# A change to a kernel

A Trainium2 kernel in Tile for eight cores. Each change is traced through the code before it is run; then its result is given, and at the end why.

## The inputs

From the reference program:

~~~python
kernel_name = 'mk_flamingo_gated_d2_seqx_r8_d5ba0e'
~~~

The reference program's inputs, by name, type and shape, before any split over the cores:

~~~text
x: bfloat16 [32, 64, 512]
ctx_4096: bfloat16 [32, 64, 512]
g_xattn: bfloat16 [2]
g_ffn: bfloat16 [2]
L0_xattn_Wq: bfloat16 [64, 64]
L0_xattn_bq: bfloat16 [64]
L0_xattn_Wk: bfloat16 [64, 64]
L0_xattn_bk: bfloat16 [64]
L0_xattn_Wv: bfloat16 [64, 64]
L0_xattn_bv: bfloat16 [64]
L0_xattn_Wo: bfloat16 [64, 64]
L0_xattn_bo: bfloat16 [64]
L0_ffn_route_w: bfloat16 [8, 512]
L0_ffn_A: bfloat16 [8, 16, 512]
L0_ffn_Bw: bfloat16 [8, 512, 16]
L1_xattn_Wq: bfloat16 [1536, 512]
L1_xattn_Wk: bfloat16 [384, 512]
L1_xattn_Wv: bfloat16 [384, 512]
L1_xattn_Wo: bfloat16 [512, 1536]
L1_ffn_router_w: bfloat16 [512, 16]
L1_ffn_router_b: bfloat16 [16]
L1_ffn_router_bias: bfloat16 [16]
L1_ffn_ew1: bfloat16 [16, 512, 128]
L1_ffn_eb1: bfloat16 [16, 128]
L1_ffn_ew2: bfloat16 [16, 512, 128]
L1_ffn_eb2: bfloat16 [16, 128]
L1_ffn_ew3: bfloat16 [16, 128, 512]
L1_ffn_eb3: bfloat16 [16, 512]
L1_ffn_sw1: bfloat16 [512, 256]
L1_ffn_sb1: bfloat16 [256]
L1_ffn_sw2: bfloat16 [512, 256]
L1_ffn_sb2: bfloat16 [256]
L1_ffn_sw3: bfloat16 [256, 512]
L1_ffn_sb3: bfloat16 [512]
~~~

## The kernel

This version passes the check below.

~~~python
import concourse.bass as bass
import concourse.tile as tile
from concourse import mybir
F = mybir.dt.float32
B = mybir.dt.bfloat16
A = mybir.AluOpType
ACT = mybir.ActivationFunctionType
X = mybir.AxisListType.X
BIG = -1.0e30
NS = 8
def input_shard_spec():
    r = ("core_a", "core_b", "hbm")
    return {"x": (r, None, None), "ctx_4096": (r, None, None)}
def windows(t, p0, p1, start, nblk, blk, width):
    v = t[p0:p1, start:start + width]
    ap = v.ap
    return bass.AP(v.tensor, v.offset, [ap[0], (blk, nblk), (1, width)])
def kernel(tc, ins, outs):
    nc = tc.nc
    V, S, G, T, SP = nc.vector, nc.scalar, nc.gpsimd, nc.tensor, nc.sync
    out = outs[0]
    from contextlib import ExitStack
    with ExitStack() as es:
        cp = es.enter_context(tc.sbuf_pool(name="const", bufs=1))
        wk = es.enter_context(tc.sbuf_pool(name="work", bufs=2))
        ps = es.enter_context(tc.psum_pool(name="ps", bufs=1))
        cur = [0]
        def bank():
            return ps.tile([128, 512], F, name="bank", tag=f"a{cur[0]}", bufs=4)
        def tbank():
            return ps.tile([128, 8, 128], B, name="tbank", tag=f"a{cur[0]}", bufs=4)
        share = {"qT": "kbd", "oT": "qbd", "pexp": "vm", "vT": "kpm", "pT": "kpm", "gb": "md", "x2": "xg", "rd": "ee0", "x3": "ee0", "x3T": "xT0", "vS": "ee1", "on": "ee2"}
        def wt(shape, dt, name, bufs=1):
            return wk.tile(shape, dt, name=name, tag=f"{share.get(name, name)}_{cur[0]}", bufs=bufs)
        with tc.block(schedule_with_timeline_sim=True):
            xb = cp.tile([128, 2, 512], B, name="xb")
            cb = cp.tile([128, 2, 512], B, name="cb")
            x_v = ins["x"].rearrange("(g b) c d -> (b c) g d", b=2)
            c_v = ins["ctx_4096"].rearrange("(g b) c d -> (b c) g d", b=2)
            w0 = cp.tile([64, 4, 64], B, name="w0")
            b0 = cp.tile([4, 64], B, name="b0")
            gts = cp.tile([128, 4], B, name="gts")
            SP.dma_start(out=xb[:], in_=x_v)
            S.dma_start(out=cb[:], in_=c_v)
            SP.dma_start(out=w0[:, 1, :], in_=ins["L0_xattn_Wk"][:, :])
            S.dma_start(out=w0[:, 0, :], in_=ins["L0_xattn_Wq"][:, :])
            SP.dma_start(out=b0[1:2, :], in_=ins["L0_xattn_bk"][:].unsqueeze(0))
            S.dma_start(out=b0[0:1, :], in_=ins["L0_xattn_bq"][:].unsqueeze(0))
            SP.dma_start(out=b0[2:3, :], in_=ins["L0_xattn_bv"][:].unsqueeze(0))
            S.preload_act_table_set("natural_log_exp_and_others")
            SP.dma_start(out=w0[:, 2, :], in_=ins["L0_xattn_Wv"][:, :])
            SP.dma_start(out=w0[:, 3, :], in_=ins["L0_xattn_Wo"][:, :])
            SP.dma_start(out=b0[3:4, :], in_=ins["L0_xattn_bo"][:].unsqueeze(0))
            SP.dma_start(out=gts[:, 0:2], in_=ins["g_xattn"][:].partition_broadcast(128))
            SP.dma_start(out=gts[:, 2:4], in_=ins["g_ffn"][:].partition_broadcast(128))
            rw0 = cp.tile([8, 512], B, name="rw0")
            SP.dma_start(out=rw0[:], in_=ins["L0_ffn_route_w"][:, :])
            bwn = cp.tile([128, 4, 8, 16], B, name="bwn")
            bwl = cp.tile([128, 8, 64], B, name="bwl")
            SP.dma_start(out=bwl[:], in_=ins["L0_ffn_Bw"].rearrange("e (p k) r -> p e (k r)", k=4))
            at = cp.tile([128, 4, 128], B, name="at")
            SP.dma_start_transpose(out=at[:], in_=ins["L0_ffn_A"].rearrange("e r d -> (e r) d"))
            ctxT = cp.tile([128, 4, 256], B, name="ctxT")
            SP.dma_start_transpose(out=ctxT[:], in_=ins["ctx_4096"].rearrange("b c d -> (b c) d"))
            rbias = cp.tile([128, 16], B, name="rbias")
            SP.dma_start(out=rbias[:], in_=ins["L1_ffn_router_bias"][:].partition_broadcast(128))
            rbc = cp.tile([16, 1], B, name="rbc")
            SP.dma_start(out=rbc[:], in_=ins["L1_ffn_router_bias"][:].unsqueeze(1))
            wkT = cp.tile([128, 4, 384], B, name="wkT")
            SP.dma_start_transpose(out=wkT[:], in_=ins["L1_xattn_Wk"][:, :])
            wvT = cp.tile([128, 4, 384], B, name="wvT")
            SP.dma_start_transpose(out=wvT[:], in_=ins["L1_xattn_Wv"][:, :])
            wqT = cp.tile([128, 4, 1536], B, name="wqT", tag="wqT")
            SP.dma_start_transpose(out=wqT[:], in_=ins["L1_xattn_Wq"][:, :])
            woT = cp.tile([128, 12, 512], B, name="woT", tag="woT")
            SP.dma_start_transpose(out=woT[:], in_=ins["L1_xattn_Wo"][:, :])
            rw1 = cp.tile([128, 4, 16], B, name="rw1")
            SP.dma_start(out=rw1[:], in_=ins["L1_ffn_router_w"].rearrange("(p k) e -> p k e", k=4))
            rb = cp.tile([128, 16], B, name="rb")
            SP.dma_start(out=rb[:], in_=ins["L1_ffn_router_b"][:].partition_broadcast(128))
            ebn = cp.tile([18, 2, 128], B, name="ebn")
            for i in (0, 1):
                SP.dma_start(out=ebn[0:16, i, :], in_=ins[f"L1_ffn_eb{i+1}"][:, :])
                SP.dma_start(out=ebn[16:18, i, :], in_=ins[f"L1_ffn_sb{i+1}"][:].rearrange("(a b) -> a b", b=128))
            eb3 = cp.tile([17, 512], B, name="eb3")
            SP.dma_start(out=eb3[0:16, :], in_=ins["L1_ffn_eb3"][:, :])
            SP.dma_start(out=eb3[16:17, :], in_=ins["L1_ffn_sb3"][:].unsqueeze(0))
            sw = [cp.tile([128, 4, 256], B, name=f"sw{i}") for i in (1, 2)]
            for i in (0, 1):
                SP.dma_start(out=sw[i][:], in_=ins[f"L1_ffn_sw{i+1}"].rearrange("(p k) i -> p k i", k=4))
            sw3 = cp.tile([128, 2, 512], B, name="sw3")
            SP.dma_start(out=sw3[:], in_=ins["L1_ffn_sw3"].rearrange("(c p) d -> p c d", p=128))
            ew12 = [cp.tile([128, NS, 4, 128], B, name=f"ew{i+1}") for i in (0, 1)]
            ew3 = cp.tile([128, NS, 512], B, name="ew3")
            def load_expert(e, t1, t2, t3):
                for i, t in ((0, t1), (1, t2)):
                    SP.dma_start(out=t, in_=ins[f"L1_ffn_ew{i+1}"][bass.ds(e, 1)].rearrange("e (p k) i -> p (e k) i", k=4))
                SP.dma_start(out=t3, in_=ins["L1_ffn_ew3"][bass.ds(e, 1)].rearrange("e i d -> i (e d)"))
            ident = cp.tile([128, 128], B, name="ident")
            G.memset(ident[:], 1.0)
            G.affine_select(out=ident[:], in_=ident[:], pattern=[[-1, 128]], compare_op=A.is_equal, fill=0.0, base=0, channel_multiplier=1)
            m32 = cp.tile([32, 47], B, name="m32")
            G.memset(m32[:], 0.0)
            G.affine_select(out=m32[:], in_=m32[:], pattern=[[1, 47]], compare_op=A.is_ge, fill=BIG, base=0, channel_multiplier=-1)
            G.affine_select(out=m32[:], in_=m32[:], pattern=[[-1, 47]], compare_op=A.is_ge, fill=BIG, base=15, channel_multiplier=1)
            zer = cp.tile([128, 128], B, name="zer")
            G.memset(zer[:], 0.0)
            hblk = cp.tile([128, 4, 32], B, name="hblk")
            dblk = cp.tile([128, 4, 8], B, name="dblk")
            G.memset(hblk[:], 0.0)
            G.memset(dblk[:], 0.0)
            mask = cp.tile([128, 47], B, name="mask")
            negi = cp.tile([128, 32], B, name="negi")
            for j in range(4):
                r = slice(32 * j, 32 * j + 32)
                G.memset(hblk[r, j, :], 1.0)
                G.memset(dblk[r, j, :], 1.0)
            hmask = cp.tile([128, 4], F, name="hmask")
            gmask = cp.tile([128, 4], F, name="gmask")
            epsT = cp.tile([128, 1], F, name="epsT")
            def consts():
                V.memset(epsT[:], 1e-5)
                V.tensor_reduce(out=hmask[:], in_=ident[:].rearrange("p (q h d) -> p h q d", q=4, d=8), op=A.add, axis=mybir.AxisListType.XY)
                V.tensor_reduce(out=gmask[:], in_=ident[:].rearrange("p (g r) -> p g r", g=4), op=A.add, axis=X)
                for j in range(4):
                    r = slice(32 * j, 32 * j + 32)
                    V.tensor_copy(out=mask[r, :], in_=m32[:])
                    V.tensor_scalar(out=negi[r, :], in0=ident[r, r], scalar1=-1.0, scalar2=None, op0=A.mult)
            tg = cp.tile([128, 4], F, name="tg")
            w0T = cp.tile([128, 4, 128], B, name="w0T")
            G.memset(w0T[:], 0.0)
            bia = cp.tile([128, 4], F, name="bia")
            bkm = cp.tile([128, 4], F, name="bkm")
            def w0_prep():
                pw, pw2 = bank(), bank()
                for i in (1, 0):
                    for h in range(2):
                        T.matmul(pw[64 * h:64 * h + 64, 64 * i:64 * i + 64], lhsT=w0[:, i, :], rhs=ident[0:64, 0:64], start=True, stop=True, tile_position=(0, 64 * h))
                for h in range(2):
                    r = slice(64 * h, 64 * h + 64)
                    V.tensor_copy(out=w0T[r, 0:2, r], in_=pw[r, 0:128].rearrange("p (a b) -> p a b", a=2))
                for h in range(2):
                    T.matmul(pw2[64 * h:64 * h + 64, 256:260], lhsT=b0[:], rhs=ident[0:4, 0:4], start=True, stop=True, tile_position=(0, 64 * h))
                for i in (2, 3):
                    for h in range(2):
                        T.matmul(pw2[64 * h:64 * h + 64, 64 * i:64 * i + 64], lhsT=w0[:, i, :], rhs=ident[0:64, 0:64], start=True, stop=True, tile_position=(0, 64 * h))
                V.tensor_copy(out=bia[:], in_=pw2[:, 256:260])
                V.tensor_scalar(out=bkm[:], in0=gmask[:], scalar1=bia[:, 1:2], scalar2=None, op0=A.mult)
                for h in range(2):
                    r = slice(64 * h, 64 * h + 64)
                    V.tensor_copy(out=w0T[r, 2:4, r], in_=pw2[r, 128:256].rearrange("p (a b) -> p a b", a=2))
            ebT = cp.tile([128, 2, 18], F, name="ebT")
            hid = cp.tile([128, 4, 4, 128], B, name="hid")
            kT = cp.tile([96, 4, 4, 128], B, name="kT")
            SC = 8.0 ** -0.5
            RS = 96.0 ** -0.5
            mrep = mask[:].unsqueeze(1)
            mine = [cp.tile([128, 512], B, name=f"mine{P}") for P in range(2)]
            tbo = cp.tile([128, 1], F, name="tbo")
            rT = cp.tile([128, 4, 8], B, name="rT")
            bwT = cp.tile([128, 4, 128], B, name="bwT")
            def gate_prep():
                eg = cp.tile([128, 4], F, name="eg")
                V.tensor_scalar(out=eg[:], in0=gts[:], scalar1=20.0, scalar2=-20.0, op0=A.min, op1=A.max)
                S.activation(out=eg[:], in_=eg[:], func=ACT.Exp, scale=2.0)
                V.tensor_scalar(out=eg[:], in0=eg[:], scalar1=1.0, scalar2=None, op0=A.add)
                V.reciprocal(out=eg[:], in_=eg[:])
                V.tensor_scalar(out=tg[:], in0=eg[:], scalar1=-2.0, scalar2=1.0, op0=A.mult, op1=A.add)
                V.tensor_tensor(out=tbo[:], in0=bia[:, 3:4], in1=tg[:, 0:1], op=A.mult)
            def ffn_prep():
                pr = tbank()
                V.tensor_copy(out=bwn[:], in_=bwl[:].rearrange("p e (k r) -> p k e r", k=4))
                for k in range(4):
                    T.transpose(pr[:, 4 + (k // 2), 64 * (k % 2):64 * (k % 2) + 8], rw0[:, 128 * k:128 * k + 128], ident[0:8, 0:8])
                    T.transpose(pr[:, k, :], bwn[:, k, :, :].rearrange("p e r -> p (e r)"), ident[:])
                V.tensor_copy(out=bwT[:].rearrange("p a b -> p (a b)").rearrange("p (o k) -> p k o", k=4), in_=pr[:, 0:4, :])
                for k in range(4):
                    V.tensor_copy(out=rT[:, k, :], in_=pr[:, 4 + (k // 2), 64 * (k % 2):64 * (k % 2) + 8])
            def layernorm(src):
                st = wt([128, 6], F, "st", 2)
                mv = wt([128, 2], F, "mv", 2)
                rs = wt([128, 1], F, "rs", 2)
                xn = wt([128, 512], B, "xn")
                V.bn_stats(out=st[:], in_=src)
                V.bn_aggr(out=mv[:], in_=st[:])
                S.activation(out=rs[:], in_=mv[:, 1:2], func=ACT.Ln, bias=epsT[:])
                S.activation(out=rs[:], in_=rs[:], func=ACT.Exp, scale=-0.5)
                V.tensor_scalar(out=xn[:], in0=src, scalar1=mv[:, 0:1], scalar2=rs[:], op0=A.subtract, op1=A.mult)
                return xn
            def layernorm_v(src):
                st = wt([128, 6], F, "st", 2)
                mv = wt([128, 2], F, "mv", 2)
                hv = wt([128, 1], F, "hv")
                y = wt([128, 2], F, "ny")
                xn = wt([128, 512], B, "xn")
                I = mybir.dt.int32
                V.bn_stats(out=st[:], in_=src)
                V.bn_aggr(out=mv[:], in_=st[:])
                V.tensor_scalar(out=hv[:], in0=mv[:, 1:2], scalar1=1e-5, scalar2=None, op0=A.add)
                V.tensor_scalar(out=y[:, 0:1].bitcast(I), in0=hv[:].bitcast(I), scalar1=1, scalar2=None, op0=A.logical_shift_right)
                V.tensor_scalar(out=y[:, 0:1].bitcast(I), in0=y[:, 0:1].bitcast(I), scalar1=-1, scalar2=0x5F3759DF, op0=A.mult, op1=A.add)
                V.tensor_scalar(out=hv[:], in0=hv[:], scalar1=-0.5, scalar2=None, op0=A.mult)
                for _ in range(4):
                    V.tensor_scalar(out=y[:, 1:2], in0=y[:, 0:1], scalar1=y[:, 0:1], scalar2=hv[:], op0=A.mult, op1=A.mult)
                    V.scalar_tensor_tensor(out=y[:, 0:1], in0=y[:, 1:2], scalar=1.5, in1=y[:, 0:1], op0=A.add, op1=A.mult)
                V.tensor_scalar(out=xn[:], in0=src, scalar1=mv[:, 0:1], scalar2=y[:, 0:1], op0=A.subtract, op1=A.mult)
                return xn
            def l0_attn(P):
                xn0 = xn0s[P]
                x1 = wt([128, 512], F, "x1")
                kp = wt([128, 576], B, "kp")
                vp = wt([128, 576], B, "vp")
                qp = wt([128, 560], B, "qp")
                md = wt([128, 4, 560], B, "md")
                kpm = wt([128, 4, 576], B, "kpm")
                qpm = wt([128, 4, 560], B, "qpm")
                for t in (kp, vp):
                    G.memset(t[:, 0:8], 0.0)
                    G.memset(t[:, 520:576], 0.0)
                G.memset(qp[:, 0:15], 0.0)
                G.memset(qp[:, 527:560], 0.0)
                G.memset(kpm[:, :, 0:8], 0.0)
                G.memset(kpm[:, :, 520:576], 0.0)
                G.memset(md[:, :, 0:15], 0.0)
                G.memset(md[:, :, 527:560], 0.0)
                pk, pv, pq = bank(), bank(), bank()
                T.matmul(pk[:], lhsT=w0T[:, 1, :], rhs=cb[:, P, :], start=True, stop=True)
                for g in range(4):
                    S.activation(out=kpm[:, g, 8:520], in_=pk[:], func=ACT.Identity, bias=bkm[:, g:g + 1], scale=gmask[:, g:g + 1])
                    if g == 1:
                        S.activation(out=kp[:, 8:520], in_=pk[:], func=ACT.Identity, bias=bia[:, 1:2])
                T.matmul(pq[:], lhsT=w0T[:, 0, :], rhs=xn0[:], start=True, stop=True)
                V.tensor_scalar(out=qp[:, 15:527], in0=pq[:], scalar1=bia[:, 0:1], scalar2=SC, op0=A.add, op1=A.mult)
                T.matmul(pv[:], lhsT=w0T[:, 2, :], rhs=cb[:, P, :], start=True, stop=True)
                kbd = wt([128, 18, 4, 32], B, "kbd")
                vm = wt([128, 18, 4, 32], B, "vm")
                qbd = wt([128, 16, 4, 32], B, "qbd")
                for h in range(4):
                    V.tensor_scalar(out=qbd[:, :, h, :], in0=qp[:, 15:527].rearrange("p (a b) -> p a b", b=32), scalar1=hmask[:, h:h + 1], scalar2=None, op0=A.mult)
                S.activation(out=vp[:, 8:520], in_=pv[:], func=ACT.Identity, bias=bia[:, 2:3])
                mx = wt([128, 4, 16], B, "mx")
                def s_stage(g):
                    for u in range(2):
                        sp = bank()
                        T.matmul(sp[:, 0:376], lhsT=ident[:], rhs=mrep.to_broadcast([128, 8, 47]), start=True, stop=False, skip_group_check=True)
                        for i in range(8):
                            ii = 8 * u + i
                            T.matmul(sp[:, 47 * i:47 * i + 47], lhsT=qbd[:, ii, :, :].rearrange("p a b -> p (a b)"),
                                     rhs=kpm[:, g, 32 * ii:32 * ii + 47], start=False, stop=(i == 7), skip_group_check=True)
                        us = slice(8 * u, 8 * u + 8)
                        V.tensor_reduce(out=mx[:, g, us], in_=sp[:, 0:376].rearrange("p (i s) -> p i s", s=47), op=A.max, axis=X)
                        G.tensor_tensor(out=md[:, g, 15 + 256 * u:271 + 256 * u].rearrange("p (a b) -> p a b", b=32), in0=mx[:, g, us].unsqueeze(2).to_broadcast([128, 8, 32]),
                                        in1=negi[:].unsqueeze(1).to_broadcast([128, 8, 32]), op=A.mult)
                def expand_k():
                    for h in range(4):
                        V.tensor_scalar(out=kbd[:, :, h, :], in0=kp[:].rearrange("p (a b) -> p a b", b=32), scalar1=hmask[:, h:h + 1], scalar2=None, op0=A.mult)
                def expand_q(g):
                    V.tensor_scalar(out=qpm[:, g, :], in0=qp[:], scalar1=gmask[:, g:g + 1], scalar2=None, op0=A.mult)
                def expand_v():
                    for h in range(4):
                        V.tensor_scalar(out=vm[:, :, h, :], in0=vp[:].rearrange("p (a b) -> p a b", b=32), scalar1=hmask[:, h:h + 1], scalar2=None, op0=A.mult)
                def t_stage(g):
                    ee = wt([128, 17, 47], B, f"ee{g}")
                    for j0, n in ((0, 8), (8, 9)):
                        st = bank()
                        T.matmul(st[:, 0:47 * n], lhsT=ident[:], rhs=mrep.to_broadcast([128, n, 47]), start=True, stop=False, skip_group_check=True)
                        for i in range(n):
                            j = j0 + i
                            T.matmul(st[:, 47 * i:47 * i + 47], lhsT=kbd[:, j, :, :].rearrange("p a b -> p (a b)"),
                                     rhs=qpm[:, g, 32 * j:32 * j + 47], start=False, stop=False, skip_group_check=True)
                        T.matmul(st[:, 0:47 * n], lhsT=hblk[:].rearrange("p a b -> p (a b)"), rhs=windows(md[:, g, :], 0, 128, 32 * j0, n, 32, 47), start=False, stop=True, skip_group_check=True)
                        S.activation(out=ee[:, j0:j0 + n, :].rearrange("p a b -> p (a b)"), in_=st[:, 0:47 * n], func=ACT.Exp)
                    return ee
                def v_stage(g, ee):
                    r = slice(32 * g, 32 * g + 32)
                    for j in range(17):
                        lo, hi = max(0, 32 * j - 15), min(512, 32 * j + 32)
                        o = 32 * j - 15
                        T.matmul(num[r, lo:hi], lhsT=vT[:, j, r], rhs=ee[:, j, lo - o:hi - o], start=False, stop=(j == 16), skip_group_check=True, tile_position=(0, 32 * g))
                    db = dblk[:].rearrange("p a b -> p (a b)")
                    T.matmul(den[r, :], lhsT=db, rhs=ee[:, 0:16, 15:47], start=True, stop=False, skip_group_check=True, tile_position=(0, 32 * g))
                    T.matmul(den[r, :].rearrange("p (a b) -> p a b", b=32)[:, :, 17:32], lhsT=db, rhs=ee[:, 1:17, 0:15], start=False, stop=True, skip_group_check=True, tile_position=(0, 32 * g))
                yield
                s_stage(0)
                yield
                expand_k()
                expand_q(0)
                s_stage(1)
                yield
                es_ = [t_stage(0)]
                yield
                expand_q(1)
                s_stage(2)
                yield
                es_.append(t_stage(1))
                yield
                expand_q(2)
                s_stage(3)
                yield
                es_.append(t_stage(2))
                yield
                expand_q(3)
                expand_v()
                vT = wt([128, 17, 128], B, "vT")
                for j0, n in ((0, 8), (8, 8), (16, 1)):
                    pt = tbank()
                    for j in range(n):
                        T.transpose(pt[:, j, :], vm[:, j0 + j, :, :].rearrange("p a b -> p (a b)"), ident[:])
                    S.copy(out=vT[:, j0:j0 + n, :], in_=pt[:, 0:n, :])
                yield
                es_.append(t_stage(3))
                xg = wt([128, 512], F, "xg")
                G.tensor_scalar(out=xg[:], in0=xb[:, P, :], scalar1=tbo[:], scalar2=None, op0=A.add)
                yield
                num, den = bank(), bank()
                T.matmul(num[:], lhsT=zer[:], rhs=cb[:, 0, :], start=True, stop=False, skip_group_check=True)
                for g in range(4):
                    v_stage(g, es_[g])
                    yield
                rd = wt([128, 512], F, "rd")
                S.activation(out=rd[:], in_=den[:], func=ACT.Ln)
                S.activation(out=rd[:], in_=rd[:], func=ACT.Exp, scale=-1.0)
                on = wt([128, 512], B, "on")
                V.tensor_tensor(out=on[:], in0=num[:], in1=rd[:], op=A.mult)
                po = bank()
                T.matmul(po[:], lhsT=w0T[:, 3, :], rhs=on[:], start=True, stop=True)
                V.scalar_tensor_tensor(out=x1[:], in0=po[:], scalar=tg[:, 0:1], in1=xg[:], op0=A.mult, op1=A.add)
                return x1
            def l0_ffn(P, x1):
                x2 = wt([128, 512], F, "x2")
                xn1 = layernorm(x1[:])
                pt = tbank()
                for k in range(4):
                    T.transpose(pt[:, k, :], xn1[:, 128 * k:128 * k + 128], ident[:])
                yield
                xT = wt([128, 4, 128], B, "xT0")
                V.tensor_copy(out=xT[:], in_=pt[:, 0:4, :])
                ph = bank()
                for k in range(4):
                    T.matmul(ph[:, 128:136], lhsT=xT[:, k, :], rhs=rT[:, k, :], start=(k == 0), stop=(k == 3))
                ph2 = bank()
                for k in range(4):
                    T.matmul(ph2[:, 0:128], lhsT=xT[:, k, :], rhs=at[:, k, :], start=(k == 0), stop=(k == 3))
                lg = wt([128, 8], F, "lg")
                V.tensor_copy(out=lg[:], in_=ph[:, 128:136])
                m1 = wt([128, 1], F, "m1")
                V.tensor_reduce(out=m1[:], in_=lg[:], op=A.max, axis=X)
                rw = wt([128, 8], F, "rw")
                V.scalar_tensor_tensor(out=rw[:], in0=lg[:], scalar=m1[:], in1=lg[:], op0=A.is_equal, op1=A.mult)
                wh = wt([128, 8, 16], B, "wh")
                V.tensor_tensor(out=wh[:], in0=ph2[:, 0:128].rearrange("p (e r) -> p e r", r=16), in1=rw[:].unsqueeze(2).to_broadcast([128, 8, 16]), op=A.mult)
                yield
                pt2 = tbank()
                T.transpose(pt2[:, 0, :], wh[:].rearrange("p a b -> p (a b)"), ident[:])
                whT = wt([128, 128], B, "whT")
                V.tensor_copy(out=whT[:], in_=pt2[:, 0, :])
                py = bank()
                T.matmul(py[:], lhsT=whT[:], rhs=bwT[:].rearrange("p a b -> p (a b)"), start=True, stop=True)
                V.scalar_tensor_tensor(out=x2[:], in0=py[:], scalar=tg[:, 2:3], in1=x1[:], op0=A.mult, op1=A.add)
                return x2
            def ctx_prep():
                V.tensor_copy(out=hid[:, :, :, 0:64], in_=ctxT[:].rearrange("p k (b s) -> p k b s", b=4))
                for v2 in range(2):
                    pk = bank()
                    for vv in range(2):
                        kv = 2 * v2 + vv
                        for k in range(4):
                            T.matmul(pk[0:96, 256 * vv:256 * vv + 256], lhsT=wkT[:, k, 96 * kv:96 * kv + 96], rhs=ctxT[:, k, :], start=(k == 0), stop=(k == 3))
                    S.copy(out=kT[:, 2 * v2:2 * v2 + 2, :, 0:64], in_=pk[0:96, :].rearrange("p (v b s) -> p v b s", v=2, b=4))
            def l1_attn(P, x2):
                x3 = wt([128, 512], F, "x3")
                xn2 = layernorm(x2[:])
                b0_ = 2 * P
                pt = tbank()
                for k in range(4):
                    T.transpose(pt[:, k, :], xn2[:, 128 * k:128 * k + 128], ident[:])
                V.tensor_copy(out=hid[:, :, b0_:b0_ + 2, 64:128], in_=pt[:, 0:4, :].rearrange("p k (b s) -> p k b s", b=2))
                yield
                lat = hid[:, :, b0_:b0_ + 2, 64:128]
                qT = wt([96, 2, 16, 64], B, "qT")
                vS = wt([128, 2, 384], B, "vS")
                pk = bank()
                for kv in range(4):
                    for k in range(4):
                        T.matmul(pk[0:96, 128 * kv:128 * kv + 128], lhsT=wkT[:, k, 96 * kv:96 * kv + 96], rhs=lat[:, k], start=(k == 0), stop=(k == 3))
                S.copy(out=kT[:, :, b0_:b0_ + 2, 64:128], in_=pk[0:96, :].rearrange("p (v b s) -> p v b s", v=4, b=2))
                for h4 in range(4):
                    pq = bank()
                    for hh in range(4):
                        h = 4 * h4 + hh
                        for k in range(4):
                            T.matmul(pq[0:96, 128 * hh:128 * hh + 128], lhsT=wqT[:, k, 96 * h:96 * h + 96], rhs=lat[:, k], start=(k == 0), stop=(k == 3))
                    (S.copy if h4 % 2 else V.tensor_copy)(out=qT[:, :, 4 * h4:4 * h4 + 4, :].rearrange("p b h q -> p h b q"), in_=pq[0:96, :].rearrange("p (h b q) -> p h b q", h=4, b=2))
                    yield
                for b in range(2):
                    pv = bank()
                    for k in range(4):
                        T.matmul(pv[:, 0:384], lhsT=hid[:, k, b0_ + b, :], rhs=wvT[:, k, :], start=(k == 0), stop=(k == 3))
                    (S.copy if b % 2 else V.tensor_copy)(out=vS[:, b, :], in_=pv[:, 0:384])
                oT = wt([128, 12, 128], B, "oT")
                pexps = wt([128, 2, 8, 128], B, "pexp")
                pTs = wt([128, 2, 8, 128], B, "pT")
                for b in range(2):
                    pexp, pT = pexps[:, b], pTs[:, b]
                    sm = wt([128, 8], F, "sm", 2)
                    nm = wt([128, 8], F, "nm", 2)
                    ri = wt([128, 8], F, "ri", 2)
                    yield
                    for u in range(2):
                        sc = bank()
                        for i in range(4):
                            ii = 4 * u + i
                            kv, hf = ii // 2, ii % 2
                            T.matmul(sc[:, 128 * i:128 * i + 128], lhsT=qT[:, b, 4 * kv + 2 * hf:4 * kv + 2 * hf + 2, :].rearrange("p h q -> p (h q)"),
                                     rhs=kT[:, kv, b0_ + b, :], start=True, stop=True)
                        us = slice(4 * u, 4 * u + 4)
                        V.tensor_reduce(out=nm[:, us], in_=sc[:].rearrange("p (i s) -> p i s", s=128), op=A.max, axis=X)
                        V.tensor_scalar(out=nm[:, us], in0=nm[:, us], scalar1=-RS, scalar2=None, op0=A.mult)
                        for i in range(4):
                            S.activation(out=pexp[:, 4 * u + i, :], in_=sc[:, 128 * i:128 * i + 128], func=ACT.Exp, scale=RS, bias=nm[:, 4 * u + i:4 * u + i + 1], accum_out=sm[:, 4 * u + i:4 * u + i + 1])
                        V.reciprocal(out=ri[:, us], in_=sm[:, us])
                        V.tensor_tensor(out=pexp[:, us, :], in0=pexp[:, us, :], in1=ri[:, us].unsqueeze(2).to_broadcast([128, 4, 128]), op=A.mult)
                    yield
                    pt = tbank()
                    for i in range(8):
                        T.transpose(pt[:, i, :], pexp[:, i, :], ident[:])
                    V.tensor_copy(out=pT, in_=pt[:])
                    segs = ((0, 0, 96, 0), (0, 96, 32, 1), (1, 0, 64, 1), (1, 64, 64, 2), (2, 0, 32, 2), (2, 32, 32, 3), (2, 64, 64, 3))
                    yield
                    for k2 in range(2):
                        po = bank()
                        for kv in (2 * k2, 2 * k2 + 1):
                            pr4 = pT[:, 2 * kv:2 * kv + 2, :].rearrange("p a (g q) -> p (a g) q", g=2)
                            used = [0, 0, 0, 0]
                            for c, p0, n, g in segs:
                                col = 96 * kv + used[g]
                                used[g] += n
                                cc = 3 * (kv - 2 * k2) + c
                                T.matmul(po[p0:p0 + n, 64 * cc:64 * cc + 64], lhsT=vS[:, b, col:col + n], rhs=pr4[:, g, :], start=True, stop=True, tile_position=(0, p0), skip_group_check=True)
                        (S.copy if k2 else V.tensor_copy)(out=oT[:, 6 * k2:6 * k2 + 6, 64 * b:64 * b + 64], in_=po[:, 0:384].rearrange("p (c q) -> p c q", q=64))
                yield
                py = bank()
                for c in range(12):
                    T.matmul(py[:], lhsT=oT[:, c, :], rhs=woT[:, c, :], start=(c == 0), stop=(c == 11))
                V.scalar_tensor_tensor(out=x3[:], in0=py[:], scalar=tg[:, 1:2], in1=x2[:], op0=A.mult, op1=A.add)
                return x3
            perm = cp.tile([18, 18], B, name="perm")
            idx = cp.tile([1, 17], mybir.dt.int32, name="idx")
            def rank_prep():
                tri = cp.tile([16, 16], F, name="tri")
                io = cp.tile([16, 16], F, name="io")
                ic = cp.tile([16, 1], B, name="ic")
                G.memset(tri[:], 1.0)
                G.affine_select(out=tri[:], in_=tri[:], pattern=[[-1, 16]], compare_op=A.is_gt, fill=0.0, base=0, channel_multiplier=1)
                G.iota(io[:], pattern=[[1, 16]], base=0, channel_multiplier=0, allow_small_or_imprecise_dtypes=True)
                G.iota(ic[:], pattern=[[0, 1]], base=0, channel_multiplier=1, allow_small_or_imprecise_dtypes=True)
                rbf = cp.tile([16, 1], F, name="rbf")
                c1 = cp.tile([16, 16], F, name="c1")
                c2 = cp.tile([16, 16], F, name="c2")
                rk = cp.tile([16, 1], F, name="rk")
                V.tensor_copy(out=rbf[:], in_=rbc[:])
                V.tensor_scalar(out=c1[:], in0=rbias[0:16, :], scalar1=rbf[:], scalar2=None, op0=A.is_gt)
                V.scalar_tensor_tensor(out=c2[:], in0=rbias[0:16, :], scalar=rbf[:], in1=tri[:], op0=A.is_equal, op1=A.mult)
                V.tensor_tensor(out=c1[:], in0=c1[:], in1=c2[:], op=A.add)
                V.tensor_reduce(out=rk[:], in_=c1[:], op=A.add, axis=X)
                V.tensor_copy(out=perm[:], in_=ident[0:18, 0:18])
                V.tensor_scalar(out=perm[0:16, 0:16], in0=io[:], scalar1=rk[:], scalar2=None, op0=A.is_equal)
                bf = cp.tile([1, 16], F, name="bf")
                m8 = cp.tile([1, 8], F, name="m8b")
                V.tensor_copy(out=bf[:], in_=rbias[0:1, :])
                V.max(out=m8[:], in_=bf[:])
                V.tensor_scalar(out=m8[:, 1:2], in0=m8[:, 1:2], scalar1=-1.01, scalar2=None, op0=A.add)
                V.tensor_scalar(out=bf[:], in0=bf[:], scalar1=m8[:, 1:2], scalar2=None, op0=A.is_ge)
                cn = cp.tile([1, 1], F, name="cn")
                V.tensor_reduce(out=cn[:], in_=bf[:], op=A.add, axis=X)
                V.tensor_copy(out=idx[:, 16:17], in_=cn[:])
                pi = bank()
                T.matmul(pi[0:1, 0:16], lhsT=ic[:], rhs=perm[0:16, 0:16], start=True, stop=True)
                V.tensor_copy(out=idx[:, 0:16], in_=pi[0:1, 0:16])
                for s in range(NS):
                    e = nc.values_load(idx[0:1, s:s + 1], engines={mybir.EngineType.SP}, min_val=0, max_val=15)
                    load_expert(e, ew12[0][:, s], ew12[1][:, s], ew3[:, s, :])
            def moe_prep():
                pb = bank()
                for i in (0, 1):
                    T.matmul(pb[:, 18 * i:18 * i + 18], lhsT=ebn[:, i, :], rhs=perm[:], start=True, stop=True)
                V.tensor_copy(out=ebT[:], in_=pb[:, 0:36].rearrange("p (a b) -> p a b", a=2))
            def gate_rows(out, lo, n, gT):
                for r in range(n):
                    T.matmul(out[:, 128 * r:128 * r + 128], lhsT=perm[0:16, lo + r:lo + r + 1].to_broadcast([16, 128]), rhs=gT[0:16, :], start=True, stop=True)
            def expert(ph, s1, hh, w1, w2, ei, x3T):
                for a, w in ((0, w1), (1, w2)):
                    for k in range(4):
                        T.matmul(ph[:, 128 * a:128 * a + 128], lhsT=w(k), rhs=x3T[:, k, :], start=(k == 0), stop=(k == 3))
                S.activation(out=s1, in_=ph[:, 0:128], func=ACT.Silu, bias=ebT[:, 0, ei:ei + 1])
                V.scalar_tensor_tensor(out=hh, in0=ph[:, 128:256], scalar=ebT[:, 1, ei:ei + 1], in1=s1, op0=A.add, op1=A.mult)
            engs = (mybir.EngineType.PE, mybir.EngineType.DVE, mybir.EngineType.Activation)
            many = []
            def more_experts(P, x3, x3T, gT):
                if not many:
                    many.append(nc.values_load(idx[0:1, 16:17], engines=set(engs) | {mybir.EngineType.SP}, min_val=0, max_val=16))
                with tc.If(many[0] > NS):
                    acc2 = bank()
                    for s in range(NS, 16):
                        t1 = wt([128, 4, 128], B, "f1")
                        t2 = wt([128, 4, 128], B, "f2")
                        t3 = wt([128, 512], B, "f3")
                        e = nc.values_load(idx[0:1, s:s + 1], engines={mybir.EngineType.SP}, min_val=0, max_val=15)
                        load_expert(e, t1[:], t2[:], t3[:])
                        ph, pg = bank(), bank()
                        gate_rows(pg, s, 1, gT)
                        f4 = wt([128, 128], B, "f4")
                        f5 = wt([128, 128], B, "f5")
                        expert(ph, f4[:], f5[:], lambda k: t1[:, k, :], lambda k: t2[:, k, :], s, x3T)
                        V.tensor_tensor(out=f5[:], in0=f5[:], in1=pg[:, 0:128], op=A.mult)
                        T.matmul(acc2[:], lhsT=f5[:], rhs=t3[:], start=(s == NS), stop=(s == 15))
                    V.scalar_tensor_tensor(out=x3[:], in0=acc2[:], scalar=tg[:, 3:4], in1=x3[:], op0=A.mult, op1=A.add)
            def moe(P, x3):
                xn3 = layernorm_v(x3[:])
                x3T = wt([128, 4, 128], B, "x3T")
                pt = tbank()
                for k in range(4):
                    T.transpose(pt[:, k, :], xn3[:].rearrange("p (d k) -> p k d", k=4)[:, k, :], ident[:])
                V.tensor_copy(out=x3T[:], in_=pt[:, 0:4, :])
                yield
                gT = wt([17, 128], B, "gT")
                V.memset(gT[:], 1.0)
                pl = bank()
                for k in range(4):
                    T.matmul(pl[:, 0:16], lhsT=x3T[:, k, :], rhs=rw1[:, k, :], start=(k == 0), stop=(k == 3))
                lg = wt([128, 16], F, "lg1")
                V.tensor_tensor(out=lg[:], in0=pl[:, 0:16], in1=rb[:], op=A.add)
                nm = wt([128, 1], F, "nm1")
                V.tensor_reduce(out=nm[:], in_=lg[:], op=A.max, axis=X)
                V.tensor_scalar(out=nm[:], in0=nm[:], scalar1=-0.5, scalar2=None, op0=A.mult)
                ssum = wt([128, 1], F, "ssum")
                pr1 = wt([128, 16], F, "pr1")
                S.activation(out=lg[:], in_=lg[:], func=ACT.Tanh, scale=0.5, bias=nm[:])
                V.tensor_scalar(out=pr1[:], in0=lg[:], scalar1=-1.0, scalar2=1.0, op0=A.mult, op1=A.add)
                V.reciprocal(out=pr1[:], in_=pr1[:])
                V.scalar_tensor_tensor(out=pr1[:], in0=lg[:], scalar=1.0, in1=pr1[:], op0=A.add, op1=A.mult)
                V.tensor_reduce(out=ssum[:], in_=pr1[:], op=A.add, axis=X)
                V.reciprocal(out=ssum[:], in_=ssum[:])
                scr = wt([128, 16], F, "scr")
                V.scalar_tensor_tensor(out=scr[:], in0=pr1[:], scalar=ssum[:], in1=rbias[:], op0=A.mult, op1=A.add)
                m8 = wt([128, 8], F, "m8")
                V.max(out=m8[:], in_=scr[:])
                gt = wt([128, 16], B, "gt")
                V.scalar_tensor_tensor(out=gt[:], in0=scr[:], scalar=m8[:, 1:2], in1=scr[:], op0=A.is_ge, op1=A.mult)
                yield
                pg = tbank()
                T.transpose(pg[0:16, 0, :], gt[:], ident[:])
                V.tensor_copy(out=gT[0:16, :], in_=pg[0:16, 0, :])
                gb = wt([128, NS, 128], B, "gb")
                for q in range(NS // 4):
                    pgb = bank()
                    gate_rows(pgb, 4 * q, 4, gT)
                    (S.copy if q % 2 else V.tensor_copy)(out=gb[:, 4 * q:4 * q + 4, :], in_=pgb[:].rearrange("p (a b) -> p a b", a=4))
                yield
                more_experts(P, x3, x3T, gT)
                acc = bank()
                T.matmul(acc[:], lhsT=gT[:], rhs=eb3[:], start=True, stop=False)
                for e2 in range(1 + NS // 2):
                    ph = bank()
                    hh = wt([128, 2, 128], B, "hh", 2)
                    s1 = wt([128, 2, 128], B, "s1", 2)
                    for z in range(2):
                        s = 2 * e2 + z - 2
                        if s < 0:
                            w = [lambda k, a=a: sw[a][:, k, 128 * z:128 * z + 128] for a in range(2)]
                        else:
                            w = [lambda k, a=a: ew12[a][:, s, k, :] for a in range(2)]
                        expert(ph[:, 256 * z:256 * z + 256], s1[:, z, :], hh[:, z, :], w[0], w[1], s if s >= 0 else 18 + s, x3T)
                    if e2 > 0:
                        V.tensor_tensor(out=hh[:], in0=hh[:], in1=gb[:, 2 * e2 - 2:2 * e2, :], op=A.mult)
                    yield
                    for z in range(2):
                        s = 2 * e2 + z - 2
                        w3 = sw3[:, s + 2, :] if s < 0 else ew3[:, s, :]
                        T.matmul(acc[:], lhsT=hh[:, z, :], rhs=w3, start=False, stop=(s == NS - 1))
                V.scalar_tensor_tensor(out=mine[P][:], in0=acc[:], scalar=tg[:, 3:4], in1=x3[:], op0=A.mult, op1=A.add)
            def late():
                stack = ExitStack()
                seen = set()
                for i in reversed(nc.cur_bb.bb.instructions):
                    if i.engine in engs and i.engine not in seen:
                        seen.add(i.engine)
                        stack.enter_context(tc.issue_after(i))
                return stack
            def stream(P):
                x1 = yield from l0_attn(P)
                yield
                x2 = yield from l0_ffn(P, x1)
                yield
                x3 = yield from l1_attn(P, x2)
                yield
                yield from moe(P, x3)
            with tc.manual_schedule(engines={mybir.EngineType.DVE}):
                consts()
                xn0s = []
                for P in range(2):
                    cur[0] = P
                    xn0s.append(layernorm(xb[:, P, :]))
                cur[0] = 0
                w0_prep()
            gens = [stream(0), stream(1)]
            step = [0, 0]
            alive = [True, True]
            events = {4: gate_prep, 9: ffn_prep, 11: rank_prep, 17: ctx_prep, 24: moe_prep}
            LAG = 7
            def advance(P):
                if not alive[P]:
                    return
                cur[0] = P
                try:
                    next(gens[P])
                except StopIteration:
                    alive[P] = False
                step[P] += 1
                f = events.get(step[P]) if P == 0 else None
                if f:
                    with late():
                        f()
            while any(alive):
                advance(0)
                if step[0] > LAG or not alive[0]:
                    advance(1)
        every = [cp.tile([128, 8, 512], B, name=f"every{P}", tag=("wqT", "woT")[P]) for P in range(2)]
        ov = out.rearrange("(r h b) c d -> h (b c) r d", h=2, b=2)
        with tc.collective(replica_groups=[list(range(8))], shared_outs=[e[:] for e in every], sems=2) as cc:
            for P in range(2):
                cc.remote_dma_broadcast_einops(every[P][:], mine[P][:], remote_sem=cc.sems[P], repeat="R p f -> S p R f")
            for P in range(2):
                cc.wait_inc(cc.sems[P], 16, acquire=[every[P][:]])
        for P in range(2):
            (SP if P == 0 else S).dma_start(out=ov[P], in_=every[P][:])
~~~

## The check

Each version is built for the chip and then run in the instruction-level simulator with its race detector on. The run must end, and the outputs must be finite and agree with the reference within bounds. A version can fail by a data race, a semaphore race, a deadlock, NaN or inf, wrong values, a read of memory that it has not written, or a refusal by the build. The simulator fills memory that was never written with NaN and refuses most reads of bytes that still belong to an earlier tile. Tile gives a tile its slot at its first write; tiles of one tag take their slots in the order in which the code first writes them, while other ready work may be reordered; a deadlock over slots is found when the kernel is built.

## Change 1, to the kernel above

~~~diff
--- before.py
+++ after.py
@@ -176,6 +176,10 @@
                 V.tensor_copy(out=bwT[:].rearrange("p a b -> p (a b)").rearrange("p (o k) -> p k o", k=4), in_=pr[:, 0:4, :])
                 for k in range(4):
                     V.tensor_copy(out=rT[:, k, :], in_=pr[:, 4 + (k // 2), 64 * (k % 2):64 * (k % 2) + 8])
+            def warm(rhs, n):
+                b = bank()
+                for _ in range(n):
+                    T.matmul(b[:, 0:rhs.free_size()], lhsT=ident[:], rhs=rhs, start=True, stop=True)
             def layernorm(src):
                 st = wt([128, 6], F, "st", 2)
                 mv = wt([128, 2], F, "mv", 2)
@@ -200,8 +204,9 @@
                 V.tensor_scalar(out=y[:, 0:1].bitcast(I), in0=hv[:].bitcast(I), scalar1=1, scalar2=None, op0=A.logical_shift_right)
                 V.tensor_scalar(out=y[:, 0:1].bitcast(I), in0=y[:, 0:1].bitcast(I), scalar1=-1, scalar2=0x5F3759DF, op0=A.mult, op1=A.add)
                 V.tensor_scalar(out=hv[:], in0=hv[:], scalar1=-0.5, scalar2=None, op0=A.mult)
-                for _ in range(4):
-                    V.tensor_scalar(out=y[:, 1:2], in0=y[:, 0:1], scalar1=y[:, 0:1], scalar2=hv[:], op0=A.mult, op1=A.mult)
+                for _ in range(3):
+                    V.tensor_tensor(out=y[:, 1:2], in0=y[:, 0:1], in1=y[:, 0:1], op=A.mult)
+                    V.tensor_tensor(out=y[:, 1:2], in0=y[:, 1:2], in1=hv[:], op=A.mult)
                     V.scalar_tensor_tensor(out=y[:, 0:1], in0=y[:, 1:2], scalar=1.5, in1=y[:, 0:1], op0=A.add, op1=A.mult)
                 V.tensor_scalar(out=xn[:], in0=src, scalar1=mv[:, 0:1], scalar2=y[:, 0:1], op0=A.subtract, op1=A.mult)
                 return xn
@@ -516,7 +521,7 @@
                         T.matmul(acc2[:], lhsT=f5[:], rhs=t3[:], start=(s == NS), stop=(s == 15))
                     V.scalar_tensor_tensor(out=x3[:], in0=acc2[:], scalar=tg[:, 3:4], in1=x3[:], op0=A.mult, op1=A.add)
             def moe(P, x3):
-                xn3 = layernorm_v(x3[:])
+                xn3 = (layernorm_v if P else layernorm)(x3[:])
                 x3T = wt([128, 4, 128], B, "x3T")
                 pt = tbank()
                 for k in range(4):
@@ -532,13 +537,17 @@
                 V.tensor_tensor(out=lg[:], in0=pl[:, 0:16], in1=rb[:], op=A.add)
                 nm = wt([128, 1], F, "nm1")
                 V.tensor_reduce(out=nm[:], in_=lg[:], op=A.max, axis=X)
-                V.tensor_scalar(out=nm[:], in0=nm[:], scalar1=-0.5, scalar2=None, op0=A.mult)
                 ssum = wt([128, 1], F, "ssum")
                 pr1 = wt([128, 16], F, "pr1")
-                S.activation(out=lg[:], in_=lg[:], func=ACT.Tanh, scale=0.5, bias=nm[:])
-                V.tensor_scalar(out=pr1[:], in0=lg[:], scalar1=-1.0, scalar2=1.0, op0=A.mult, op1=A.add)
-                V.reciprocal(out=pr1[:], in_=pr1[:])
-                V.scalar_tensor_tensor(out=pr1[:], in0=lg[:], scalar=1.0, in1=pr1[:], op0=A.add, op1=A.mult)
+                if P == 0:
+                    V.tensor_scalar(out=nm[:], in0=nm[:], scalar1=-1.0, scalar2=None, op0=A.mult)
+                    S.activation(out=pr1[:], in_=lg[:], func=ACT.Exp, bias=nm[:])
+                else:
+                    V.tensor_scalar(out=nm[:], in0=nm[:], scalar1=-0.5, scalar2=None, op0=A.mult)
+                    S.activation(out=lg[:], in_=lg[:], func=ACT.Tanh, scale=0.5, bias=nm[:])
+                    V.tensor_scalar(out=pr1[:], in0=lg[:], scalar1=-1.0, scalar2=1.0, op0=A.mult, op1=A.add)
+                    V.reciprocal(out=pr1[:], in_=pr1[:])
+                    V.scalar_tensor_tensor(out=pr1[:], in0=lg[:], scalar=1.0, in1=pr1[:], op0=A.add, op1=A.mult)
                 V.tensor_reduce(out=ssum[:], in_=pr1[:], op=A.add, axis=X)
                 V.reciprocal(out=ssum[:], in_=ssum[:])
                 scr = wt([128, 16], F, "scr")
@@ -557,13 +566,11 @@
                     gate_rows(pgb, 4 * q, 4, gT)
                     (S.copy if q % 2 else V.tensor_copy)(out=gb[:, 4 * q:4 * q + 4, :], in_=pgb[:].rearrange("p (a b) -> p a b", a=4))
                 yield
-                more_experts(P, x3, x3T, gT)
                 acc = bank()
-                T.matmul(acc[:], lhsT=gT[:], rhs=eb3[:], start=True, stop=False)
                 for e2 in range(1 + NS // 2):
                     ph = bank()
-                    hh = wt([128, 2, 128], B, "hh", 2)
-                    s1 = wt([128, 2, 128], B, "s1", 2)
+                    hh = wt([128, 2, 128], B, "hh", 3)
+                    s1 = wt([128, 2, 128], B, "s1", 3)
                     for z in range(2):
                         s = 2 * e2 + z - 2
                         if s < 0:
@@ -577,7 +584,9 @@
                     for z in range(2):
                         s = 2 * e2 + z - 2
                         w3 = sw3[:, s + 2, :] if s < 0 else ew3[:, s, :]
-                        T.matmul(acc[:], lhsT=hh[:, z, :], rhs=w3, start=False, stop=(s == NS - 1))
+                        T.matmul(acc[:], lhsT=hh[:, z, :], rhs=w3, start=(s == -2), stop=False)
+                T.matmul(acc[:], lhsT=gT[:], rhs=eb3[:], start=False, stop=True)
+                more_experts(P, x3, x3T, gT)
                 V.scalar_tensor_tensor(out=mine[P][:], in0=acc[:], scalar=tg[:, 3:4], in1=x3[:], op0=A.mult, op1=A.add)
             def late():
                 stack = ExitStack()
@@ -607,7 +616,7 @@
             step = [0, 0]
             alive = [True, True]
             events = {4: gate_prep, 9: ffn_prep, 11: rank_prep, 17: ctx_prep, 24: moe_prep}
-            LAG = 7
+            LAG = 4
             def advance(P):
                 if not alive[P]:
                     return
~~~

### Trace

1. The hunks, in order.
   - `warm` is defined: one bank of the current tag and `n` matmuls.
   - `layernorm_v`: four trips become three, and a two-scalar `V.tensor_scalar` becomes two `V.tensor_tensor` on `y` and `hv`.
   - `moe`, first line: stream 0 takes `layernorm` (tags `st`, `mv`, `rs`, `xn`), stream 1 keeps `layernorm_v`.
   - Router softmax: stream 0 uses Exp into `pr1`, stream 1 keeps Tanh.
   - `more_experts` leaves its place before `acc`. The `eb3` matmul leaves the head of the group. `hh` and `s1` get 3 slots.
   - In the expert loop `start=(s == -2), stop=False`. After the loop come the `eb3` matmul with `stop=True`, then `more_experts`, then the final read.
   - `LAG` goes from 7 to 4.

2. Does `warm` leave an unwritten or unreleased bank? No printed line calls `warm(`, so `bank()` inside it never runs. It emits nothing.

3. Newton steps. The old trip computed `(y*y)*hv` with `hv = -0.5*v`. The new one writes `y[:, 1:2] = y*y`, then multiplies it by `hv[:]`, the same product. `scalar_tensor_tensor` then gives `(y1 + 1.5)*y0`. Both inputs are fp32 [128,1] SBUF tiles starting at partition 0, so they share a quadrant and the two-input hang condition for VectorE is not met. The same-engine read-after-write is between tracked tile accesses, so Tile adds the waits. With the magic constant the start is off by about 3.4e-2. Each trip maps e to about 1.5e²: 1.7e-3, 4.5e-6, about 3e-11. Three trips reach fp32 rounding, and `xn` is bf16 anyway.

4. Stream 0's `layernorm`. It reads `epsT`, written in `consts()` before any stream starts, and it writes `rs` (2 slots), used by its earlier calls in the same stream. Ln then Exp with scale -0.5 gives (v+eps)^-0.5. The Trainium skill's page on ScalarE measures Exp at 165 ULP, about 2e-5 relative, well under bf16 rounding. `xn` has one slot. Its earlier tile, `xn2`, was last read by the transposes at the start of `l1_attn`, so it is free.

5. Softmax for stream 0. `nm = -max`, `pr1 = exp(lg - max)`, then `ssum` sums `pr1` and is inverted. The old form with t = tanh((lg-max)/2) gives (1+t)/(1-t) = exp(lg-max), so the quantity is the same. Is `pr1` written before the reduction on both branches? Stream 0 writes all 16 columns by the activation, stream 1 by `tensor_scalar`. The bias `nm` is fp32 [128,1]. The `lg` values are not needed later, because `scr` reads only `pr1`, `ssum` and `rbias`. A near tie in the top-2 choice could flip, but the shift is tiny next to the bf16 operands that feed the logits.

6. The accumulation group. For e2=0, z=0: s = -2, so `start=True` falls on the first matmul into `acc`, over all 128 partitions and 512 columns. For e2=0, z=1: s = -1, `start=False`. For e2=2: s = 2, 3, both False. For e2=4: s = 6, 7, False. The `eb3` matmul follows with `start=False, stop=True`, K=17 on both operands. The bank holds only this group, since `ph` is another tile and two live tiles do not share a bank, so no foreign `first_mm` clears its bits. All ten expert matmuls and one bias matmul are summed once each. gT row 16 is 1.0 from `V.memset(gT[:], 1.0)`, and rows 0-15 come from the copy out of `pg`. The total equals the old one.

7. Do the four banks of tag a0 suffice with `acc` now live across the `If`? Outside the block, first writes run ph(e2=0), acc, ph(e2=1), ..., ph(e2=4). Each `ph` is read by Silu and by the `scalar_tensor_tensor`, then freed, and at the end only `acc` is held.
   - In the block, `acc2 = bank()` takes a slot only at its first matmul. Trip s=8: `gate_rows` writes pg8, `expert` writes ph8, then acc2. Held, if none is freed within the trip: acc, pg8, ph8, acc2, exactly four.
   - Trip s=9: pg9 needs a slot. pg8's last reader is the `f5` multiply, which comes before the acc2 matmul of s=8 and does not depend on pg9. ph8's last reader is earlier still.
   - Trip s=12 repeats this. At s=15, acc2 gets `stop=True` and is read inside the block.
   - Would strict rotation give pg9 the slot of `acc`? Slots come from a free pool. The former code also held acc2 across fifteen later bank tiles of one tag, which rotation over four could not serve. There is no cycle, though no bank is spare.

8. Data across the moved `If`. It reads `x3T`, `gT`, `tg`, `idx`, `perm`, `ebT`. `x3T` (tag xT0) and `gT` (one slot) have no later tile in the stream. `x3` is updated in place by `acc2`, and the final line reads `acc` and `x3` afterwards, so the extra experts still count. If the branch is not taken, `x3` is unchanged and `acc` is complete. `many` is filled on the first call: stream 0 reaches it in its 40th advance, while stream 1 is near its 35th, so the register load precedes both uses. `f1` to `f5` keep their tags.
   - Does the `If` cut stream 1 in a bad place? Stream 1 has a written `hh` and an unwritten or open `acc` under tag a1. The block touches a0 only, and it cannot wait on stream 1's later work.

9. `LAG = 4`. Stream 1 starts once `step[0]` is 5. Shared preparations sit at stream 0 steps 4, 9, 11, 17 and 24. Stream 1 reads `tbo` around its step 10, `rT` and `bwT` around 17, `kT` context columns after 19, and `ebT` after 34. Stream 0 is always ahead, so each write is traced first. Work tags and bank tags carry the stream number, so closer interleaving adds no slot contention. `late()` scans `nc.cur_bb`. All events fall by step 24, before the first `If` at 40, so it still finds the current block's instructions, and its edges point only backward.

10. Space. `hh` and `s1` are 512 bytes each. One more slot each, for two streams, adds 2048 bytes. The const pool sums to about 88.6 kB and the work pool to about 2 x 51.8 kB, 192.3 kB in total against about 212,800 bytes. About 20 kB is left.

11. Weighing. No certain fault was met. The riskiest new access is the bank allocation inside the `If` while `acc` is held. It is closed by `V.tensor_tensor(out=f5[:], in0=f5[:], in1=pg[:, 0:128], op=A.mult)`, which releases `pg` within the trip. Next comes a routing flip from the changed rounding in stream 0, judged small. The forecast is that the version passes.

Verdict before the run: it passes the check (chance of passing: 88 in 100).

### Result

The version deadlocked.

~~~text
concourse.bass_interp.DeadlockException: Deadlock detected!
Tile bank_2120 (needed by I-2101, BassTileConditionalBlock from kernel.py::507) is waiting for a slot of tag 'a0' of pool 'ps' (bufs=4); only 1 of that tag's slots is held (by bank_1849), but this control-flow block can't start until as many are free as its body uses.
If the tiles on a line above must be live at the same time, raise bufs= for their tag or give some of them another tag.
Core 0, ins I-2368, InstTensorScalarPtr from kernel.py::590 deadlocked waiting for instruction I-2367, InstTensorScalarPtr from kernel.py::522 to complete in instruction I-2368
Core 0, ins I-2476, BassTileConditionalBlock from kernel.py::507 deadlocked waiting for instruction I-2349, InstDMACopy from kernel.py::98 to start in instruction I-2476
Core 0, ins I-2743, InstTensorScalarPtr from kernel.py::590 deadlocked waiting for instruction I-2742, InstTensorScalarPtr from kernel.py::522 to complete in instruction I-2743
Core 0, ins I-2794, BassTileRelease from test.py::544 deadlocked waiting for instruction I-2743, InstTensorScalarPtr from kernel.py::590 to complete in instruction I-2794
Core 0, ins I-2794, BassTileRelease from test.py::544 deadlocked waiting for instruction I-2368, InstTensorScalarPtr from kernel.py::590 to complete in instruction I-2794
Core 0, ins I-2794, BassTileRelease from test.py::544 deadlocked waiting for instruction I-2742, InstTensorScalarPtr from kernel.py::522 to complete in instruction I-2794
Core 0, ins I-2794, BassTileRelease from test.py::544 deadlocked waiting for instruction I-2367, InstTensorScalarPtr from kernel.py::522 to complete in instruction I-2794
Core 0, ins I-2798, BassTileRelease from test.py::544 deadlocked waiting for instruction I-2508, InstTensorScalarPtr from kernel.py::501 to complete in instruction I-2798
Core 0, ins I-2798, BassTileRelease from test.py::544 deadlocked waiting for instruction I-2231, InstActivation from kernel.py::500 to complete in instruction I-2798
[cut]
~~~

## Trying a fix

The message says the block of line 507, I-2101, cannot start until as many `a0` slots are free as its body uses, while `bank_1849`, by the code `acc`, holds one. Trip 8 writes `pg`, `ph` and `acc2`; trip 9 writes another `pg` and `ph`, so the body likely claims all four. `acc` is released only after line 590 (I-2368), which waits for I-2367, the `x3` update of line 522 inside the block: a cycle. Moving `more_experts` behind the group set it off. Stream 1 repeats it on `a1` (I-2743, I-2742). The list is cut. One repair is to empty `acc` before the block. Adding it into `x3` first keeps the block late, as the change wanted; `more_experts` then adds to `x3`, and a copy fills `mine[P]`. One edit serves both streams.

~~~diff
--- before.py
+++ after.py
@@ -587,6 +587,7 @@
                         T.matmul(acc[:], lhsT=hh[:, z, :], rhs=w3, start=(s == -2), stop=False)
                 T.matmul(acc[:], lhsT=gT[:], rhs=eb3[:], start=False, stop=True)
+                V.scalar_tensor_tensor(out=x3[:], in0=acc[:], scalar=tg[:, 3:4], in1=x3[:], op0=A.mult, op1=A.add)
                 more_experts(P, x3, x3T, gT)
-                V.scalar_tensor_tensor(out=mine[P][:], in0=acc[:], scalar=tg[:, 3:4], in1=x3[:], op0=A.mult, op1=A.add)
+                V.tensor_copy(out=mine[P][:], in_=x3[:])
             def late():
                 stack = ExitStack()
~~~

The last reader of `acc` now precedes the block and needs nothing from it, so all four slots of `a0`, and later of `a1`, can be free when a block starts. `x3` stays fp32 and is rounded once, in the copy to `mine[P]`; no tile is added. A fault hidden behind the deadlock remains possible, in the closer interleaving of `LAG = 4` or in stream 0's changed router rounding. Neither shows in the code, so a pass is expected. Chance of passing: 88 in 100.

The patched version passed the check.

The pass confirms that emptying `acc` before the block removes the deadlock for both streams; the patched version was not run on a chip. The patch cures the fault and keeps the block late. It gives up the direct write from `acc` to `mine[P]`: each stream gains a copy, and `x3` takes the two sums in the other order. Calling `more_experts` before the first write of `acc`, as in the first kernel, is another place to mend.

## Why change 1 failed

The rule stands in the message: a control-flow block "can't start until as many are free as its body uses". The free slots are counted for the whole `tc.If` at its start, so a release inside the trips comes too late to let the block start. With one of the four `a0` slots held, three were free and did not suffice, so the body's claim was all four. In the first kernel the call stood before `acc` was written, and the stream held no long-lived bank when the block began.

On a chip. The build stops while the instructions are being ordered, so no program exists and nothing reaches a chip.

The trace in hindsight. Step 7 went wrong. It listed "acc, pg8, ph8, acc2, exactly four", reused slots trip by trip, and concluded "There is no cycle, though no bank is spare." That is how slots are reused, not when a block may start. It did not check whether a block is scheduled as one unit.

The printed code showed the rest: `bufs=4`, two `bank()` calls in each of eight trips beside `acc2`, and `acc` live from before the block to a reader that needs the block's `x3`. The remark that slots come from a free pool says how slots are reused, not when a block may start.

Step 11 named the right place, then closed it with the `f5` multiply, a release that comes only after the block has started. On waiting, step 8 asked only about stream 1, and missed the slot that `acc` holds in its own stream. Step 7 also miscounted: in the former code `acc2` was first written after the first `pg` and `ph`, so fourteen later bank tiles followed it, not fifteen, which does not change its point about rotation. The Newton count of step 3 and the accumulation group of step 6 hold on recount. The feared routing flip did not fail the patched version, which has the same softmax.

To carry over. When a `tc.If` comes after the first write of a tile that its body does not use and whose release waits for the block, add that tile's slot to all the slots of its tag that the body uses, as one claim at the block's start; the sum must not exceed `bufs`. Fresh tiles made in each trip of an unrolled loop can raise that claim to the full `bufs`.
